# A change to a kernel

A Trainium2 kernel in Tile. Each change is traced through the code before it is run; then its result is given, and at the end why.

## The inputs

The reference program's inputs, by name, type and shape:

~~~text
L0_attn_x: float32 [4, 512, 256]
L0_attn_wq: float32 [2048, 256]
L0_attn_wk: float32 [512, 256]
L0_attn_wv: float32 [512, 256]
L0_attn_wo: float32 [256, 2048]
L0_attn_key_weights: float32 [16]
L0_ffn_router_w: float32 [256, 8]
L0_ffn_router_b: float32 [8]
L0_ffn_expert_w: float32 [8, 256, 256]
L0_ffn_expert_b: float32 [8, 256]
L0_ffn_proj_w: float32 [256, 256]
L0_ffn_proj_b: float32 [256]
L0_ffn_norm_w: float32 [256]
~~~

## The kernel

This version passes the check below.

~~~python
import math
from contextlib import ExitStack
import concourse.bass as bass
import concourse.tile as tile
from concourse import mybir
from concourse.masks import make_causal_mask, make_identity, make_upper_triangular
from concourse._compat import with_exitstack
F32 = mybir.dt.float32
I32 = mybir.dt.int32
AF = mybir.ActivationFunctionType
ALU = mybir.AluOpType
AX = mybir.AxisListType
P = 128
B = 4
S = 512
D = 256
H = 16
KV = 4
G = H // KV
HD = 128
E = 8
NC = D // P
NT = S // P
HALF = HD // 2
BL = 32
NB = P // BL
GB = 2
NK = GB * NT
SLOTS = 2 * NK + E - 1
PAIRS = (SLOTS + 1) // 2
EH = E // 2
LN_EPS = 1e-5
RMS_EPS = 1e-6
LOWEST = -3.0e38
@with_exitstack
def macaron_kernel(ctx: ExitStack, tc: tile.TileContext, x, wq, wk, wv, wo, key_weights, router_w, router_b,
                   expert_w, expert_b, proj_w, proj_b, norm_w, cos, sin, ramp, out):
    nc = tc.nc
    const = ctx.enter_context(tc.tile_pool(name="const", bufs=1))
    work = ctx.enter_context(tc.tile_pool(name="work", bufs=2))
    small = ctx.enter_context(tc.tile_pool(name="small", bufs=3))
    psum = ctx.enter_context(tc.tile_pool(name="psum", bufs=2, space=bass.MemoryType.PSUM))
    dram = ctx.enter_context(tc.tile_pool(name="dram", bufs=1, space=bass.MemoryType.DRAM))
    xs = [const.tile([P, NT, D], F32, tag=f"x{b}", name=f"x{b}") for b in range(B)]
    rw = const.tile([P, NC, E], F32, tag="rw", name="rw")
    rb = const.tile([P, E], F32, tag="rb", name="rb")
    rmp = const.tile([P, E], F32, tag="rmp", name="rmp")
    pw = const.tile([P, NC, D], F32, tag="pw", name="pw")
    pb = const.tile([P, D], F32, tag="pb", name="pb")
    nw = const.tile([P, D], F32, tag="nw", name="nw")
    wq_sb = const.tile([P, NC, H * HD], F32, tag="wq", name="wq_sb")
    wk_sb = const.tile([P, NC, KV * HD], F32, tag="wk", name="wk_sb")
    wv_sb = const.tile([P, NC, KV * HD], F32, tag="wv", name="wv_sb")
    wo_sb = const.tile([P, H, D], F32, tag="wo", name="wo_sb")
    kws = const.tile([P, H], F32, tag="kws", name="kws")
    cos_sb = const.tile([P, S], F32, tag="cos", name="cos_sb")
    sin_sb = const.tile([P, S], F32, tag="sin", name="sin_sb")
    def load_x(b):
        nc.sync.dma_start(xs[b], x[b * S : (b + 1) * S, :].rearrange("(t p) d -> p t d", p=P))
    load_x(0)
    nc.scalar.dma_start(rw, router_w.rearrange("(c p) e -> p c e", p=P))
    nc.scalar.dma_start(rb, router_b.partition_broadcast(P))
    nc.scalar.dma_start(rmp, ramp.partition_broadcast(P))
    def experts(who, bias_queue):
        ews = [work.tile([P, EH, NC, D], F32, tag="turned", name=f"ew_{who}_{i}") for i in range(2)]
        eb = work.tile([P, E, D], F32, tag="prT", name=f"eb_{who}")
        for j in range(4):
            for c in range(NC):
                e = 2 * j
                nc.sync.dma_start(
                    ews[e // EH][:, e % EH : e % EH + 2, c, :],
                    expert_w[e : e + 2, c * P : (c + 1) * P, :].rearrange("e p f -> p e f"),
                )
        bias_queue.dma_start(
            eb.rearrange("p e f -> p (e f)"), expert_b.rearrange("e f -> (e f)").partition_broadcast(P)
        )
        return ews, eb
    dense = {0: experts(0, nc.scalar)}
    nc.scalar.dma_start(pw, proj_w.rearrange("(c p) f -> p c f", p=P))
    nc.scalar.dma_start(pb, proj_b.partition_broadcast(P))
    nc.scalar.dma_start(nw, norm_w.partition_broadcast(P))
    for b in range(1, B):
        load_x(b)
    nc.sync.dma_start(wk_sb, wk.rearrange("(c p) n -> p c n", p=P))
    nc.sync.dma_start(wv_sb, wv.rearrange("(c p) n -> p c n", p=P))
    nc.sync.dma_start(cos_sb, cos)
    nc.sync.dma_start(sin_sb, sin)
    nc.sync.dma_start(kws, key_weights.partition_broadcast(P))
    nc.sync.dma_start(wq_sb, wq.rearrange("(c p) n -> p c n", p=P))
    nc.sync.dma_start(wo_sb, wo)
    wb = dram.tile([E, P, NC + 1, D], F32, tag="wb", name="wb")
    for i in range(2):
        nc.sync.dma_start(
            wb[i * EH : (i + 1) * EH, :, :NC, :].rearrange("e p c f -> p e (c f)"),
            dense[0][0][i].rearrange("p e c f -> p e (c f)"),
        )
    nc.sync.dma_start(wb[:, :, NC, :].rearrange("e p f -> p e f"), dense[0][1])
    ident = const.tile([P, P], F32, tag="ident", name="ident")
    make_identity(nc, ident)
    mask = const.tile([P, S], F32, tag="mask", name="mask")
    nc.gpsimd.memset(mask[:, : S - P], 0.0)
    make_causal_mask(nc, mask[:, S - P :], mask_val=LOWEST)
    mhalf = const.tile([P, NT], F32, tag="mhalf", name="mhalf")
    nc.gpsimd.memset(mhalf, -0.5)
    before = const.tile([P, P], F32, tag="before", name="before")
    make_upper_triangular(nc, before, val=1.0, diag=False)
    ones = const.tile([P, P], F32, tag="ones", name="ones")
    nc.gpsimd.memset(ones, 1.0)
    tri = const.tile([P, E, E], F32, tag="tri", name="tri")
    nc.gpsimd.memset(tri, 1.0)
    nc.gpsimd.affine_select(
        out=tri, in_=tri, compare_op=ALU.is_gt, fill=0.0, base=0, pattern=[[1, E], [-1, E]], channel_multiplier=0
    )
    count = const.tile([P, P], F32, tag="count", name="count")
    nc.gpsimd.iota(count, pattern=[[1, P]], base=0, channel_multiplier=0, allow_small_or_imprecise_dtypes=True)
    tens = const.tile([P, NK], F32, tag="tens", name="tens")
    nc.gpsimd.iota(tens, pattern=[[P, NK]], base=0, channel_multiplier=0, allow_small_or_imprecise_dtypes=True)
    token = const.tile([P, NK], F32, tag="token", name="token")
    nc.gpsimd.iota(token, pattern=[[P, NK]], base=0, channel_multiplier=1, allow_small_or_imprecise_dtypes=True)
    nc.gpsimd.tensor_scalar_mul(nw, nw, 0.5)
    nc.gpsimd.tensor_scalar_mul(kws, kws, 1.0 / math.sqrt(HD))
    def layernorm(b, xn, who):
        mv = small.tile([P, NT, 2], F32, tag="mv", name=f"mv_{who}")
        rstd = small.tile([P, NT], F32, tag="rstd", name=f"rstd_{who}")
        for t in range(NT):
            st = small.tile([P, nc.vector.BN_STATS_DIM], F32, tag="st", name=f"st_{who}_{t}")
            nc.vector.bn_stats(st, xs[b][:, t, :])
            nc.vector.bn_aggr(mv[:, t, :], st)
        nc.gpsimd.tensor_scalar_add(rstd, mv[:, :, 1], LN_EPS)
        nc.gpsimd.tensor_tensor(rstd, rstd, mhalf, ALU.pow)
        yield
        for t in range(NT):
            nc.vector.tensor_scalar(
                xn[:, t, :], xs[b][:, t, :], mv[:, t, 0:1], rstd[:, t : t + 1], ALU.subtract, ALU.mult
            )
        yield
    def transposed(xn, xnT, who):
        for c in range(NC):
            pt = psum.tile([P, S], F32, tag="pt", name=f"ptx_{who}_{c}")
            for t in range(NT):
                nc.tensor.transpose(pt[:, t * P : (t + 1) * P], xn[:, t, c * P : (c + 1) * P], ident)
            nc.scalar.copy(xnT[:, c, :], pt)
    def ffn_route(f, b, group=None):
        who = f"f{f}_{b}"
        k = NT * (b - group.first) if group else 0
        if group:
            xn = work.tile([P, NT, D], F32, tag="xf", name=f"xn_{who}", bufs=1)
            xnT = work.tile([P, NC, S], F32, tag="xfT", name=f"xnT_{who}", bufs=1)
        else:
            both = work.tile([P, 2, NT * D], F32, tag="v", name=f"xn_{who}")
            xn = both[:, 0, :].rearrange("p (t d) -> p t d", d=D)
            xnT = both[:, 1, :].rearrange("p (c s) -> p c s", s=S)
        yield from layernorm(b, xn, who)
        transposed(xn, xnT, who)
        if group:
            rows = slice(k * P, (k + NT) * P)
            nc.gpsimd.dma_start(group.xn[rows, :].rearrange("(t p) d -> p t d", p=P), xn)
        yield
        pl = psum.tile([P, NT, E], F32, tag="pj", name=f"pl_{who}")
        for t in range(NT):
            for c in range(NC):
                nc.tensor.matmul(
                    pl[:, t, :], xnT[:, c, t * P : (t + 1) * P], rw[:, c, :], start=(c == 0), stop=(c == NC - 1)
                )
        yield
        def st8(n):
            return small.tile([P, NT, E], F32, tag=n, name=f"{n}_{who}", bufs=1)
        def st1(n):
            return small.tile([P, NT], F32, tag=n, name=f"{n}_{who}", bufs=1)
        def wide(a):
            return a.unsqueeze(2).to_broadcast([P, NT, E])
        ramp_b = rmp.unsqueeze(1).to_broadcast([P, NT, E])
        def pick(values, n):
            top, last = st1(f"top{n}"), st1(f"last{n}")
            hit = group.hits[:, n - 1, k : k + NT, :] if group else st8(f"hit{n}")
            nc.vector.tensor_reduce(top, values, AX.X, ALU.max)
            nc.vector.tensor_tensor(hit, values, wide(top), ALU.is_equal)
            nc.vector.tensor_tensor(hit, hit, ramp_b, ALU.mult)
            nc.vector.tensor_reduce(last, hit, AX.X, ALU.max)
            nc.vector.tensor_tensor(hit, hit, wide(last), ALU.is_equal)
            return top, hit
        lg, rest = st8("lg"), st8("rest")
        nc.vector.tensor_tensor(lg, pl, rb.unsqueeze(1).to_broadcast([P, NT, E]), ALU.add)
        top1, hit1 = pick(lg, 1)
        nc.vector.scalar_tensor_tensor(rest, hit1, LOWEST, lg, ALU.mult, ALU.add)
        top2, hit2 = pick(rest, 2)
        e2, w1 = st1("e2"), st1("w1")
        nc.vector.tensor_tensor(e2, top2, top1, ALU.subtract)
        nc.scalar.activation(e2, e2, AF.Exp)
        for t in range(NT):
            nc.gpsimd.tensor_tensor(xn[:, t, :], xn[:, t, :], pb, ALU.add)
        yield
        nc.vector.tensor_scalar_add(w1, e2, 1.0)
        nc.vector.reciprocal(w1, w1)
        if group:
            nc.vector.tensor_scalar_mul(group.w[:, 0, k : k + NT], w1, 0.5)
            nc.vector.tensor_tensor(group.w[:, 1, k : k + NT], e2, group.w[:, 0, k : k + NT], ALU.mult)
            nc.vector.tensor_tensor(group.both[:, k : k + NT, :], hit1, hit2, ALU.add)
            for i in range(k, k + NT):
                nc.gpsimd.tensor_tensor(group.above[:, i + 1, :], group.above[:, i, :], group.both[:, i, :], ALU.add)
            nc.gpsimd.dma_start(group.res[rows, :].rearrange("(t p) d -> p t d", p=P), xn)
            return
        fw = st8("fw")
        nc.vector.tensor_tensor(e2, e2, w1, ALU.mult)
        nc.vector.tensor_tensor(hit1, hit1, wide(w1), ALU.mult)
        nc.vector.tensor_tensor(hit2, hit2, wide(e2), ALU.mult)
        nc.vector.tensor_tensor(fw, hit1, hit2, ALU.add)
        dense_routed[f, b] = xn, xnT, fw
    def ffn_experts(f, b, t, routed, weights):
        _, xnT, fw = routed
        ews, eb = weights
        who = f"f{f}_{b}_{t}"
        acc = work.tile([P, 2, D], F32, tag="ga", name=f"acc_{who}")[:, 0, :]
        for j in range(E // 2):
            ph = psum.tile([P, 2, D], F32, tag="sc", name=f"ph_{who}_{j}", bufs=3)
            i = 2 * j % EH
            for c in range(NC):
                nc.tensor.matmul(
                    ph, xnT[:, c, t * P : (t + 1) * P], ews[2 * j // EH][:, i : i + 2, c, :],
                    start=(c == 0), stop=(c == NC - 1),
                )
            h = work.tile([P, 2, D], F32, tag="h", name=f"h_{who}_{j}")
            nc.vector.tensor_tensor(h, ph, eb[:, 2 * j : 2 * j + 2, :], ALU.add)
            s = work.tile([P, 2, D], F32, tag="tb", name=f"s_{who}_{j}", bufs=3)
            nc.scalar.activation(s, h, AF.Silu)
            for i in range(2):
                e = 2 * j + i
                if e == 0:
                    nc.vector.tensor_scalar_mul(acc, s[:, i, :], fw[:, t, 0:1])
                else:
                    nc.vector.scalar_tensor_tensor(acc, s[:, i, :], fw[:, t, e : e + 1], acc, ALU.mult, ALU.add)
        return acc
    class Group:
        def __init__(self, f, first):
            self.f, self.first = f, first
            self.xn = dram.tile([NK * P, D], F32, tag=f"xn{f}", name=f"xn_dram{f}")
            self.res = dram.tile([NK * P, D], F32, tag=f"res{f}", name=f"res{f}")
            self.rows = dram.tile([SLOTS * P, D], F32, tag=f"rows{f}", name=f"rows{f}")
            def kept(shape, n, dtype=F32):
                return small.tile(shape, dtype, tag=n, name=f"{n}_{f}", bufs=1)
            self.hits = kept([P, 2, NK, E], "hits")
            self.both = kept([P, NK, E], "both")
            self.above = kept([P, NK + 1, E], "above")
            self.w = kept([P, 2, NK], "w")
            self.slot = kept([P, 2, NK], "slot", I32)
            self.source = kept([P, SLOTS], "source", I32)
            self.expert = kept([1, SLOTS], "expert", I32)
            nc.gpsimd.memset(self.above[:, 0, :], 0.0)
    def ffn_slots(g):
        f = g.f
        def tmp(shape, n, dtype=F32):
            return small.tile(shape, dtype, tag=n, name=f"{n}_{f}", bufs=1)
        def wide(shape, n):
            return work.tile(shape, F32, tag="pr", name=f"{n}_{f}", bufs=5)
        rank = psum.tile([P, NK + 1, E], F32, tag="pj", name=f"rank_{f}")
        nc.tensor.matmul(rank[:, :NK, :], ones, g.above[:, :NK, :], start=True, stop=False)
        nc.tensor.matmul(rank[:, :NK, :], before, g.both, start=False, stop=True)
        nc.tensor.matmul(rank[:, NK, :], ones, g.above[:, NK, :], start=True, stop=True)
        yield
        more = wide([P, E, NK], "more")
        nc.vector.tensor_tensor(
            more, rank[:, NK, :].unsqueeze(2).to_broadcast([P, E, NK]),
            tens.unsqueeze(1).to_broadcast([P, E, NK]), ALU.is_gt,
        )
        tiles, base = tmp([P, E], "tiles"), tmp([P, E], "base")
        nc.vector.tensor_reduce(tiles, more, AX.X, ALU.add)
        sums = wide([P, E, E], "lower")
        nc.vector.tensor_tensor(sums, tiles.unsqueeze(1).to_broadcast([P, E, E]), tri, ALU.mult)
        nc.vector.tensor_reduce(base, sums, AX.X, ALU.add)
        pos = wide([P, NK, E], "pos")
        nc.vector.scalar_tensor_tensor(
            pos, base.unsqueeze(1).to_broadcast([P, NK, E]), float(P), rank[:, :NK, :], ALU.mult, ALU.add
        )
        sel = wide([P, 2, NK, E], "sel")
        for i in range(2):
            nc.vector.tensor_tensor(sel[:, i], g.hits[:, i], pos, ALU.mult)
        slot = tmp([P, 2, NK], "slotf")
        nc.vector.tensor_reduce(slot, sel, AX.X, ALU.add)
        nc.vector.tensor_copy(g.slot, slot)
        yield
        upto = wide([P, SLOTS, E], "upto")[0:1]
        nc.vector.tensor_tensor(
            upto, base[0:1, :].unsqueeze(1).to_broadcast([1, SLOTS, E]),
            count[0:1, :SLOTS].unsqueeze(2).to_broadcast([1, SLOTS, E]), ALU.is_le,
        )
        number = tmp([P, SLOTS], "number")[0:1]
        nc.vector.tensor_reduce(number, upto, AX.X, ALU.add)
        nc.vector.tensor_scalar_add(g.expert, number, -1.0)
        tile_i, place_i = tmp([P, 2, NK], "tilei", I32), tmp([P, 2, NK], "placei", I32)
        nc.vector.tensor_single_scalar(tile_i, g.slot, 7, ALU.logical_shift_right)
        nc.vector.tensor_single_scalar(place_i, g.slot, P - 1, ALU.bitwise_and)
        tile_f, place_f = tmp([P, 2, NK], "tilef"), tmp([P, 2, NK], "placef")
        nc.vector.tensor_copy(tile_f, tile_i)
        nc.vector.tensor_copy(place_f, place_i)
        yield
        source = psum.tile([P, SLOTS], F32, tag="pt", name=f"source_{f}")
        for i in range(2):
            inn = work.tile([P, NK, SLOTS], F32, tag="h", name=f"inn_{f}_{i}")
            nc.vector.tensor_tensor(
                inn, count[:, :SLOTS].unsqueeze(1).to_broadcast([P, NK, SLOTS]),
                tile_f[:, i, :].unsqueeze(2).to_broadcast([P, NK, SLOTS]), ALU.is_equal,
            )
            nc.vector.tensor_tensor(inn, inn, token.unsqueeze(2).to_broadcast([P, NK, SLOTS]), ALU.mult)
            for j in range(GB):
                at = work.tile([P, NT, P], F32, tag="pr", name=f"at_{f}_{i}_{j}", bufs=5)
                nc.vector.tensor_tensor(
                    at, count.unsqueeze(1).to_broadcast([P, NT, P]),
                    place_f[:, i, j * NT : (j + 1) * NT].unsqueeze(2).to_broadcast([P, NT, P]), ALU.is_equal,
                )
                for t in range(NT):
                    k = j * NT + t
                    nc.tensor.matmul(
                        source, at[:, t, :], inn[:, k, :], start=(i == 0 and k == 0), stop=(i == 1 and k == NK - 1)
                    )
                yield
        nc.vector.tensor_copy(g.source, source)
    def slots_pair(g, p):
        n = min(2, SLOTS - 2 * p)
        who = f"{g.f}_{p}"
        wts = []
        xg = work.tile([P, 2, D], F32, tag="xg", name=f"xg_{who}")
        for m in range(n):
            i = 2 * p + m
            e = nc.sync.value_load(g.expert[0:1, i : i + 1], min_val=0, max_val=E - 1)
            wt = work.tile([P, 1, NC + 1, D], F32, tag="wt", name=f"wt_{who}_{m}", bufs=4)
            nc.sync.dma_start(wt, wb[bass.DynSlice(e, 1)].rearrange("e p c f -> p e c f"))
            wts.append(wt)
            nc.gpsimd.indirect_dma_start(
                xg[:, m, :], None, g.xn[:, :], bass.IndirectOffsetOnAxis(ap=g.source[:, i : i + 1], axis=0)
            )
        yield
        yield
        pt = psum.tile([P, 2, NC, P], F32, tag="pt", name=f"ptg_{who}")
        for m in range(n):
            for c in range(NC):
                nc.tensor.transpose(pt[:, m, c, :], xg[:, m, c * P : (c + 1) * P], ident)
        xT = work.tile([P, 2, NC, P], F32, tag="xT", name=f"xT_{who}", bufs=2)
        nc.scalar.copy(xT[:, :n], pt[:, :n])
        yield
        ph = psum.tile([P, 2, D], F32, tag="pt", name=f"phg_{who}")
        h = work.tile([P, 2, D], F32, tag="h", name=f"hg_{who}")
        for m in range(n):
            for c in range(NC):
                nc.tensor.matmul(ph[:, m, :], xT[:, m, c, :], wts[m][:, 0, c, :], start=(c == 0), stop=(c == NC - 1))
        for m in range(n):
            nc.vector.tensor_tensor(h[:, m, :], ph[:, m, :], wts[m][:, 0, NC, :], ALU.add)
        s = work.tile([P, 2, D], F32, tag="tb", name=f"sg_{who}", bufs=3)
        nc.scalar.activation(s[:, :n], h[:, :n], AF.Tanh, scale=0.5)
        yield
        nc.vector.scalar_tensor_tensor(h[:, :n], s[:, :n], 1.0, h[:, :n], ALU.add, ALU.mult)
        yield
        nc.sync.dma_start(g.rows[2 * p * P : (2 * p + n) * P, :].rearrange("(m p) d -> p m d", p=P), h[:, :n])
    def combine(g, k):
        who = f"{g.f}_{k}"
        ga = work.tile([P, 2, D], F32, tag="ga", name=f"ga_{who}")
        for i in range(2):
            nc.gpsimd.indirect_dma_start(
                ga[:, i, :], None, g.rows[:, :], bass.IndirectOffsetOnAxis(ap=g.slot[:, i, k : k + 1], axis=0)
            )
        yield
        yield
        yield
        acc = ga[:, 0, :]
        nc.vector.tensor_scalar_mul(acc, acc, g.w[:, 0, k : k + 1])
        nc.vector.scalar_tensor_tensor(acc, ga[:, 1, :], g.w[:, 1, k : k + 1], acc, ALU.mult, ALU.add)
        res = work.tile([P, D], F32, tag="res", name=f"res_{who}")
        nc.gpsimd.dma_start(res, g.res[k * P : (k + 1) * P, :])
        yield
        yield from ffn_finish(g.f, g.first + k // NT, k % NT, res, acc)
    def ffn_finish(f, b, t, y, acc):
        who = f"f{f}_{b}_{t}"
        pt = psum.tile([P, NC, P], F32, tag="pt", name=f"ptc_{who}")
        for c in range(NC):
            nc.tensor.transpose(pt[:, c, :], acc[:, c * P : (c + 1) * P], ident)
        accT = work.tile([P, NC, P], F32, tag="accT", name=f"accT_{who}", bufs=1)
        nc.scalar.copy(accT, pt)
        yield
        po = psum.tile([P, D], F32, tag="pj", name=f"po_{who}")
        for c in range(NC):
            nc.tensor.matmul(po, accT[:, c, :], pw[:, c, :], start=(c == 0), stop=(c == NC - 1))
        nc.vector.tensor_tensor(y, po, y, ALU.add)
        yield
        sq = work.tile([P, 2 * D], F32, tag="h", name=f"sq_{who}")[:, :D]
        ms = small.tile([P, 1], F32, tag="ms", name=f"ms_{who}")
        nc.scalar.activation(sq, y, AF.Square, accum_out=ms)
        nc.gpsimd.tensor_scalar(ms, ms, 1.0 / D, RMS_EPS, ALU.mult, ALU.add)
        nc.gpsimd.tensor_tensor(ms, ms, mhalf[:, 0:1], ALU.pow)
        yield
        nc.vector.scalar_tensor_tensor(y, y, ms, nw, ALU.mult, ALU.mult)
        nc.gpsimd.tensor_tensor(xs[b][:, t, :], xs[b][:, t, :], y, ALU.add)
        if f == 1:
            r = b * S + t * P
            queue = nc.gpsimd if b < GB else nc.sync
            queue.dma_start(out[r : r + P, :], xs[b][:, t, :])
    def rope(dst, ps, who, scale=None):
        tb = work.tile([P, S], F32, tag="tb", name=f"tb_{who}", bufs=3)
        lo, hi = slice(0, HALF), slice(HALF, HD)
        for o, i, table, t in ((slice(0, HD), slice(0, HD), cos_sb, dst), (lo, hi, sin_sb, tb), (hi, lo, sin_sb, tb)):
            if scale is None:
                nc.vector.tensor_tensor(t[o, :], ps[i, :], table[i, :], ALU.mult)
            else:
                nc.vector.scalar_tensor_tensor(t[o, :], ps[i, :], scale[i, :], table[i, :], ALU.mult, ALU.mult)
        nc.gpsimd.tensor_tensor(dst, dst, tb, ALU.add)
    def attn_prepare(b):
        who = f"a{b}"
        xn = work.tile([P, NT, D], F32, tag="xf", name=f"xn_{who}", bufs=1)
        yield from layernorm(b, xn, who)
        xnT = work.tile([P, NC, S], F32, tag="xnT", name=f"xnT_{who}")
        transposed(xn, xnT, who)
        yield
        v = work.tile([P, NT, KV * HD], F32, tag="v", name=f"v_{who}")
        for t in range(NT):
            pv = psum.tile([P, KV * HD], F32, tag="pj", name=f"pv_{who}_{t}")
            for c in range(NC):
                nc.tensor.matmul(
                    pv, xnT[:, c, t * P : (t + 1) * P], wv_sb[:, c, :], start=(c == 0), stop=(c == NC - 1)
                )
            nc.scalar.copy(v[:, t, :], pv)
            if t == 1:
                yield
        prep[b] = xnT, v
    def projected(xnT, w, h, who):
        ps = psum.tile([P, S], F32, tag="pj", name=f"pp_{who}")
        for c in range(NC):
            nc.tensor.matmul(
                ps, w[:, c, h * HD : (h + 1) * HD], xnT[:, c, :], start=(c == 0), stop=(c == NC - 1)
            )
        return ps
    def attn_k(b, kv, prep):
        kT = work.tile([P, S], F32, tag="kT", name=f"kT_{b}_{kv}")
        rope(kT, projected(prep[0], wk_sb, kv, f"k_{b}_{kv}"), f"k_{b}_{kv}")
        return kT
    def attn_q(b, h, prep):
        qT = work.tile([P, S], F32, tag="qT", name=f"qT_{b}_{h}", bufs=2 * G)
        rope(qT, projected(prep[0], wq_sb, h, f"q_{b}_{h}"), f"q_{b}_{h}", kws[:, h : h + 1])
        return qT
    def attn_scores(b, kv, ts, qs, kT):
        who = f"{b}_{kv}_{ts[0]}"
        run = sum(t + 1 for t in ts) * G * BL
        turned = work.tile([P, NB, NT * G * BL], F32, tag="turned", name=f"turned_{who}")
        first = 0
        for t in ts:
            n = (t + 1) * P
            nm = small.tile([P, G], F32, tag="nm", name=f"nm_{who}_{t}")
            sums = small.tile([P, G], F32, tag="sums", name=f"sums_{who}_{t}")
            place = turned[:, :, first * G * BL : (first + t + 1) * G * BL]
            prs = []
            for i in range(G):
                ps = psum.tile([P, S], F32, tag="sc", name=f"ps_{who}_{t}_{i}", bufs=3)
                nc.tensor.matmul(ps[:, :n], qs[i][:, t * P : n], kT[:, :n], start=True, stop=True)
                nc.vector.tensor_tensor_reduce(
                    out=ps[:, :n], in0=ps[:, :n], in1=mask[:, S - n :], scale=-1.0, scalar=-LOWEST,
                    op0=ALU.add, op1=ALU.min, accum_out=nm[:, i : i + 1],
                )
                pr = work.tile([P, S], F32, tag="pr", name=f"pr_{who}_{t}_{i}", bufs=5)
                nc.scalar.activation(
                    pr[:, :n], ps[:, :n], AF.Exp, bias=nm[:, i : i + 1], scale=-1.0, accum_out=sums[:, i : i + 1]
                )
                prs.append(pr)
            nc.vector.reciprocal(sums, sums)
            for i, pr in enumerate(prs):
                nc.scalar.mul(pr[:, :n], pr[:, :n], sums[:, i : i + 1])
                nc.vector.transpose(
                    place.rearrange("p c (j g q) -> p g j c q", g=G, q=BL)[:, i],
                    pr[:, :n].rearrange("p (j c k) -> p j c k", c=NB, k=BL),
                )
            first += t + 1
        prT = work.tile([P, NB, NT * G * BL], F32, tag="prT", name=f"prT_{who}")
        for a in range(NB):
            for c in range(NB):
                nc.sync.dma_start(
                    prT[c * BL : (c + 1) * BL, a, :run], turned[a * BL : (a + 1) * BL, c, :run]
                )
        return prT
    def attn_values(b, kv, ts, prT, v):
        oTs = []
        first = 0
        for t in ts:
            who = f"{b}_{kv}_{t}"
            po = psum.tile([P, G * P], F32, tag="po", name=f"pa_{who}", bufs=1)
            for j in range(t + 1):
                nc.tensor.matmul(
                    po.rearrange("p (a r) -> p a r", a=NB), v[:, j, kv * HD : (kv + 1) * HD],
                    prT[:, :, (first + j) * G * BL : (first + j + 1) * G * BL], start=(j == 0), stop=(j == t),
                )
            first += t + 1
            oT = work.tile([P, G, P], F32, tag="oT", name=f"oT_{who}")
            nc.scalar.copy(
                oT.rearrange("p g (a q) -> p g a q", a=NB), po.rearrange("p (a g q) -> p g a q", a=NB, g=G)
            )
            oTs.append((b, kv, t, oT))
        return oTs
    def attn_out(b, kv, t, oT):
        pw_ = psum.tile([P, D], F32, tag="pt", name=f"pw_{b}_{kv}_{t}")
        for i in range(G):
            nc.tensor.matmul(
                pw_, oT[:, i, :], wo_sb[:, kv * G + i, :], start=(i == 0), stop=(i == G - 1)
            )
        nc.vector.tensor_tensor(xs[b][:, t, :], pw_, xs[b][:, t, :], ALU.add)
    def at_once(steps):
        for _ in steps:
            pass
    def ffn_dense(f, b, weights, ahead=None):
        routed = dense_routed.pop((f, b))
        late = None
        for t in range(NT):
            acc = ffn_experts(f, b, t, routed, weights)
            if late is not None:
                at_once(ffn_finish(f, b, t - 1, routed[0][:, t - 1, :], late))
            late = acc
            if t == 1 and ahead is not None:
                at_once(ahead)
        at_once(ffn_finish(f, b, NT - 1, routed[0][:, NT - 1, :], late))
    PARTS = ((0, 1), (2,), (3,))
    NU = KV * len(PARTS)
    groups = [(b, kv) for b in range(B) for kv in range(KV)]
    units = [(g, ts) for g in range(len(groups)) for ts in PARTS]
    prep, kTs, qTs = {}, {}, {}
    def project(g, heads):
        if g >= len(groups):
            return
        b, kv = groups[g]
        for i in heads:
            if i == 0:
                kTs[g] = attn_k(b, kv, prep[b])
            qTs[g, i] = attn_q(b, kv * G + i, prep[b])
    prTs = {}
    def score(n):
        if n < len(units):
            g, ts = units[n]
            prTs[n] = attn_scores(*groups[g], ts, [qTs[g, i] for i in range(G)], kTs[g])
    dense_routed = {}
    at_once(ffn_route(0, 0))
    ffn_dense(0, 0, dense[0], ffn_route(0, 1))
    ffn_dense(0, 1, dense[0], attn_prepare(0))
    project(0, range(G))
    score(0)
    project(1, (0,))
    score(1)
    PLACES = 4
    begin = {}
    def at(place, steps):
        begin.setdefault(place, []).append(steps)
    def routed_ffn(f, first, routes, slots):
        def route(b):
            if f not in gs:
                gs[f] = Group(f, first)
            yield from ffn_route(f, b, gs[f])
        def later(steps, *args):
            yield from steps(gs[f], *args)
        for b, place in zip((first, first + 1), routes):
            at(place, route(b))
        at(slots, later(ffn_slots))
        place = slots + 8
        for p in range(PAIRS):
            at(place + 2 * p, later(slots_pair, p))
        place += 2 * PAIRS + 5
        for k in range(NK):
            at(place + 3 * k, later(combine, k))
    gs = {}
    L = PLACES * NU
    routed_ffn(0, 2, (0, 4), 10)
    routed_ffn(1, 0, (L + 20, 2 * L + 6), 2 * L + 14)
    for b in range(1, B):
        at(b * L - 24, attn_prepare(b))
    at(3 * L + 32, ffn_route(1, 2))
    running = []
    def place(i):
        running.extend(begin.get(i, ()))
        for steps in list(running):
            if next(steps, "done") == "done":
                running.remove(steps)
    waiting = []
    for n, (g, ts) in enumerate(units):
        b, kv = groups[g]
        place(PLACES * n)
        part = PARTS.index(ts)
        project(g + (2 if part == 2 else 1), ((1, 2), (3,), (0,))[part])
        place(PLACES * n + 1)
        score(n + 2)
        place(PLACES * n + 2)
        for w in waiting:
            attn_out(*w)
        place(PLACES * n + 3)
        waiting = attn_values(b, kv, ts, prTs.pop(n), prep[b][1])
    dense[1] = experts(1, nc.sync)
    for w in waiting:
        attn_out(*w)
    ffn_dense(1, B - 2, dense[1], ffn_route(1, B - 1))
    ffn_dense(1, B - 1, dense[1])
def kernel(**inputs):
    import numpy as np
    import concourse.bacc as bacc
    from concourse.bass_utils import run_bass_kernel_spmd
    def given(name):
        return np.asarray(inputs["L0_" + name])
    def rows(a):
        return np.ascontiguousarray(a.T)
    inv_freq = np.float32(1.0) / np.power(np.float32(10000.0), np.arange(HALF, dtype=np.float32) / np.float32(HALF))
    ang = inv_freq[:, None] * np.arange(S, dtype=np.float32)[None, :]
    cos, sin = np.cos(ang), np.sin(ang)
    arrays = {
        "x": np.ascontiguousarray(given("attn_x").reshape(B * S, D)),
        "wq": rows(given("attn_wq")),
        "wk": rows(given("attn_wk")),
        "wv": rows(given("attn_wv")),
        "wo": np.ascontiguousarray(given("attn_wo").T.reshape(H, HD, D).transpose(1, 0, 2)),
        "key_weights": given("attn_key_weights"),
        "router_w": given("ffn_router_w"),
        "router_b": given("ffn_router_b"),
        "expert_w": given("ffn_expert_w"),
        "expert_b": given("ffn_expert_b"),
        "proj_w": given("ffn_proj_w"),
        "proj_b": given("ffn_proj_b"),
        "norm_w": given("ffn_norm_w"),
        "cos": np.concatenate([cos, cos]).astype(np.float32),
        "sin": np.concatenate([sin, -sin]).astype(np.float32),
        "ramp": np.arange(E, 0, -1).astype(np.float32),
    }
    nc = bacc.Bacc("TRN2", target_bir_lowering=False, num_devices=1)
    args = [
        nc.dram_tensor(f"in_{name}_dram", a.shape, mybir.dt.from_np(a.dtype), kind="ExternalInput").ap()
        for name, a in arrays.items()
    ]
    out = nc.dram_tensor("out_0_dram", (B * S, D), F32, kind="ExternalOutput").ap()
    with tile.TileContext(nc) as tc:
        macaron_kernel(tc, *args, out)
    r = run_bass_kernel_spmd(nc, [{f"in_{name}_dram": a for name, a in arrays.items()}], core_ids=[0])
    return r.results[0]["out_0_dram"].reshape(B, S, D)
~~~

## The check

Each version is built for the chip and then run in the instruction-level simulator with its race detector on. The run must end, and the outputs must be finite and agree with the reference within bounds. A version can fail by a data race, a semaphore race, a deadlock, NaN or inf, wrong values, a read of memory that it has not written, or a refusal by the build. The simulator fills memory that was never written with NaN and refuses most reads of bytes that still belong to an earlier tile. Tile gives a tile its slot at its first write; tiles of one tag take their slots in the order in which the code first writes them, while other ready work may be reordered; a deadlock over slots is found when the kernel is built. The race detector takes semaphore waits and drains, with what follows from them, as order. Queue order serves between TensorE's matmuls and transposes, except in the row-tile case below; on another engine it does not order a compute instruction's write after an earlier compute instruction's read, whatever the distance. It also counts as data races, when nothing orders them, two engines on one PSUM bank and 32-partition quadrant, reads included; two matmuls from different row tiles of one tiling mode into one bank and quadrant; and two Pool instructions in which different Q7 cores both read or both write the same 16 partitions, the cores being counted from each operand's start partition. A wait on an engine's compute instruction covers its earlier compute instructions. Most reads of SBUF or PSUM bytes last written under another tensor's name are refused, padding included.

## Change 1, to the kernel above

~~~diff
--- before.py
+++ after.py
@@ -126,6 +126,7 @@
             st = small.tile([P, nc.vector.BN_STATS_DIM], F32, tag="st", name=f"st_{who}_{t}")
             nc.vector.bn_stats(st, xs[b][:, t, :])
             nc.vector.bn_aggr(mv[:, t, :], st)
+        yield
         nc.gpsimd.tensor_scalar_add(rstd, mv[:, :, 1], LN_EPS)
         nc.gpsimd.tensor_tensor(rstd, rstd, mhalf, ALU.pow)
         yield
@@ -196,6 +197,7 @@
             nc.vector.tensor_scalar_mul(group.w[:, 0, k : k + NT], w1, 0.5)
             nc.vector.tensor_tensor(group.w[:, 1, k : k + NT], e2, group.w[:, 0, k : k + NT], ALU.mult)
             nc.vector.tensor_tensor(group.both[:, k : k + NT, :], hit1, hit2, ALU.add)
+            yield
             for i in range(k, k + NT):
                 nc.gpsimd.tensor_tensor(group.above[:, i + 1, :], group.above[:, i, :], group.both[:, i, :], ALU.add)
             nc.gpsimd.dma_start(group.res[rows, :].rearrange("(t p) d -> p t d", p=P), xn)
@@ -383,6 +385,7 @@
         sq = work.tile([P, 2 * D], F32, tag="h", name=f"sq_{who}")[:, :D]
         ms = small.tile([P, 1], F32, tag="ms", name=f"ms_{who}")
         nc.scalar.activation(sq, y, AF.Square, accum_out=ms)
+        yield
         nc.gpsimd.tensor_scalar(ms, ms, 1.0 / D, RMS_EPS, ALU.mult, ALU.add)
         nc.gpsimd.tensor_tensor(ms, ms, mhalf[:, 0:1], ALU.pow)
         yield
@@ -562,7 +565,7 @@
     routed_ffn(0, 2, (0, 4), 10)
     routed_ffn(1, 0, (L + 20, 2 * L + 6), 2 * L + 14)
     for b in range(1, B):
-        at(b * L - 24, attn_prepare(b))
+        at(b * L - 26, attn_prepare(b))
     at(3 * L + 32, ffn_route(1, 2))
     running = []
     def place(i):
~~~

### Trace

1. The diff, hunk by hunk.
 - `layernorm`: a `yield` after the `bn_stats`/`bn_aggr` loop, before Pool writes `rstd`. Touches `mv`, `rstd` (small, 3 slots), and every later step of `ffn_route` and `attn_prepare`.
 - `ffn_route`, group branch: a `yield` after `group.both` is written, before the `group.above` adds and the DMA of `xn` (tag `xf`, 1 slot) to `group.res`.
 - `ffn_finish`: a `yield` between the Square and the Pool work on `ms` (3 slots). Lengthens `res` and `ms`.
 - `attn_prepare` starts at `b * L - 26`, formerly -24. Touches `prep`, `xf`, `xnT`, `v`.
 No shape, dtype, operand or tile size changes.

2. Place arithmetic. `NU` = 4*3 = 12, `L` = 48. There are 48 units, with four `place` calls each, so places run 0..191 one at a time. Each call resumes every running generator once, in order of insertion.

3. `attn_prepare(b)`: is `prep[b]` set before `project` needs it? Resumes: stats, rstd, normalise, transposes, v 0-1, v 2-3 with `prep[b] = xnT, v`. That is six. For b=1: start 22, set at 27. The first use is group 4, from unit g=2, part 2, n=8, just after place 32. For b=3: start 118, set at 123, needed after 128. The line `prep[b] = xnT, v` runs first in each case.

4. `ffn_finish` inside `combine`: combine k starts at base+3k. `res` is written at resume 4; transposes come at 5, `po` at 6, Square at 7, `ms` at 8, final use at 9. Offsets are therefore +3..+8. Combine k+2 writes `res` at +9, so two slots suffice. `ga` lives +0..+4 and k+2 starts at +6. `ms` is allocated every three places with three slots. In `ffn_dense` the generator is drained by `at_once`, so the yield alters nothing there.

5. `xf` has one slot. Route(2) of f=0 starts at 0 and now has eight resumes: stats 0, rstd 1, normalise 2, transposes 3, `pl` 4, picks 5, weights and `both` 6, `above` and the `res` DMA 7. Route(3) starts at 4 and normalises at 6, one place before route(2)'s last read of its `xn`. Does this deadlock? The new first write waits for the release. The old tile's remaining accessor, `nc.gpsimd.dma_start(group.res[rows, :]...`, needs only `xn` and the DRAM tile, nothing downstream of the new `xn`. It is ready work that may be scheduled ahead, so no cycle is visible. The same holds for route(0) of f=1 (68..75) against `attn_prepare(2)` (start 70, `xf` at 72): route(0)'s last steps use no tile behind the blocked one.

6. Does `ffn_slots` still come after the routes? For f=0, `routed_ffn(0, 2, (0, 4), 10)`. Route(3) starts at 4. Stats 4, rstd 5, normalise 6, transposes 7, `pl` 8, picks 9, `both[:, 4:8]` 10, `above` 11. Before the change it had six resumes and ended at 9.

7. `ffn_slots` first resumes at 10. It emits `nc.tensor.matmul(rank[:, :NK, :], ones, g.above[:, :NK, :], ...)` and `... g.above[:, NK, :]`, with NK=8. Who has written `above` by then? `memset(self.above[:, 0, :], 0.0)` wrote row 0; route(2), k=0, wrote rows 1..4 at place 7. Rows 5..8 come from route(3), k=4, at place 11. So the matmuls at place 10 read rows 5, 6, 7 and then 8 before any write in the code.

8. Could tracking repair this? A dependency goes by code order: the later Pool adds become writes after the read, held behind the matmuls. Row 5..8 bytes are hence unwritten on every schedule. Tag `above` has one slot, and this f=0 tile is the first under it, so no earlier value exists there. `g.both` is in order: route(3) stands earlier in `running`, so it is written at 10 before the matmul on `before`.

9. f=1: routes at 68 and 102, the latter ending at 109; slots at 110. In order, so only f=0 breaks.

10. Weighing. `prep`, `res` and `ms` close; the `xf` overlap shows no cycle. The certain fault is the f=0 read of `g.above[:, 5:9, :]` at place 10. It would feed NaN into `rank`, `pos` and `slot`, but the origin is a read of memory nobody has written, met first at those matmuls. Forecast: failure as a never-written read, with NaN as its neighbouring symptom.

Verdict before the run: it reads memory that it has not written, or goes out of bounds (chance of passing: 3 in 100).

### Result

The version read memory that it had not written, or went out of bounds.

~~~text
RuntimeError: Attempt to read data for sbuf tensor above_0_976 (id: 214) accessed memory that's partially uninitialized
~~~

## Trying a fix

Steps 6 to 8 found it: the message's `above_0_976` is the f=0 tile of tag `above`, read at place 10, one place before its last rows are written. A repair must start `ffn_slots` at 11; starting route(3) earlier would lengthen the `xf` overlap. f=1 needs nothing.

~~~diff
--- before.py
+++ after.py
@@ -563,5 +563,5 @@
     gs = {}
     L = PLACES * NU
-    routed_ffn(0, 2, (0, 4), 10)
+    routed_ffn(0, 2, (0, 4), 11)
     routed_ffn(1, 0, (L + 20, 2 * L + 6), 2 * L + 14)
     for b in range(1, B):
~~~

At place 11 route(3) stands before `ffn_slots` in `running`, so all rows of `above` precede the matmuls in code. Pairs and combines of f=0 move by one. Combine 3 ends at 65, before `attn_prepare(2)` at 70; combine 7 reads `g.w` at 72, before f=1 writes that tag at 74. The `xf` overlap already passed the build. The remaining risk is a slot cycle that the move by one place brings in, or a race that the first message hid. Chance of passing: 90 in 100.

The patched version passed the check.

The run confirms that starting the f=0 slots at place 11 is enough; it was not run on a chip. The patch cures the fault: at 11 route(3) resumes before `ffn_slots`, so insertion order in `running` alone separates them. It keeps all three yields and the -26, and gives up one place of head start for the f=0 pairs and combines. Route starts of (0, 3) with slots at 10 would also order them (not run), so "must start `ffn_slots` at 11" was too strict.

## Why change 1 failed

The deciding rule comes from the code: `for steps in list(running)` resumes each generator once per place, and consumers start at fixed places. A write that comes later in the code is held behind the read. Before the change, six resumes ended the second route at 9, one place ahead of its reader. A chip would be harmed too: TensorE would sum stale SBUF bytes into `rank`, and the resulting `g.slot` and `g.source` are row offsets for indirect DMAs.

The trace in hindsight. The forecast before the run of the change was right, and steps 6 to 8 decided it. Recounted, the routes end at 7 and 11 for f=0, and at 75 and 109 for f=1 with slots at 110; `prep[b]` is set at 27 and 123, ahead of 32 and 128. Step 5 left the single `xf` slot at "no cycle is visible"; the failing version was built without a slot deadlock, and the patched version, with the same overlap, passed. That run also bears out the outcome of step 4 for `res`, `ga` and `ms`, since the yield in `ffn_finish` stayed; it does not test the counts one by one.

To carry over. When a yield is added to a generator resumed at fixed places, recount the place of each write that another generator reads and compare it with the place of that read, for each pair of start numbers separately; within one place the order in `running` decides: here f=1 kept one place of margin and f=0 did not.
